# A change to a kernel

A Trainium2 kernel in raw Bass. Each change is traced through the code before it is run; then its result is given, and at the end why.

## The inputs

From the reference program:

~~~python
kernel_name = 'mk_adaln_d1_jaxref_r4_0b277d'
~~~

The reference program's inputs, by name, type and shape:

~~~text
L0_attn_x: float32 [2, 2048, 256]
L0_attn_W_q: float32 [256, 256]
L0_attn_b_q: float32 [256]
L0_attn_W_k: float32 [256, 256]
L0_attn_b_k: float32 [256]
L0_attn_W_v: float32 [256, 256]
L0_attn_b_v: float32 [256]
L0_attn_W_o: float32 [256, 256]
L0_attn_b_o: float32 [256]
L0_attn_W_s: float32 [256, 256]
L0_ffn_router_w: float32 [256, 8]
L0_ffn_router_b: float32 [8]
L0_ffn_w1: float32 [8, 256, 1024]
L0_ffn_b1: float32 [8, 1024]
L0_ffn_w2: float32 [8, 1024, 256]
L0_ffn_b2: float32 [8, 256]
L0_c: float32 [2, 256]
L0_wmod: float32 [256, 1536]
~~~

## The kernel

This version passes the check below. Parts that the changes do not touch are left out, as marked.

~~~python
from contextlib import ExitStack
import concourse.bass as bass
from concourse import mybir
F32 = mybir.dt.float32
BF16 = mybir.dt.bfloat16
I32 = mybir.dt.int32
U32 = mybir.dt.uint32
ALU = mybir.AluOpType
ACT = mybir.ActivationFunctionType
AX = mybir.AxisListType
P = 128
NB = 2
T = 2048
D = 256
# ... lines 15 to 18 left out
KT = T // P
NT = NB * KT
CH = 512
CT = CH // P
NCH = T // CH
EPS = 1e-5
# ... lines 25 to 30 left out
SPLIT = 3
# ... lines 32 to 34 left out
MROWS = KROWS + SPLIT
# ... lines 36 to 40 left out
ROUND = NBUF * KT
ROUNDS = G // NBUF - 1
TOPBIT = 29
class Link:
    def __init__(self, engine, sem):
        self.engine, self.sem = engine, sem
        self.base, self.round, self.per, self.n = 0, 0, 0, 0
    def loop(self, reg, per):
        self.base += self.n
        self.round, self.per, self.n = reg, per, 0
    def end(self, rounds):
        assert self.n == self.per, (self.n, self.per)
        self.base += rounds * self.per
        self.round, self.per, self.n = 0, 0, 0
    def __call__(self, ins):
        ins.then_inc(self.sem, 1)
        self.n += 1
        self.engine.wait_ge(self.sem, self.base + self.round * self.per + self.n)
def schedule():
    before = []
# ... lines 61 to 75 left out
def adaln_moe_block(nc, x, w_q, b_q, w_k, b_k, w_v, b_v, w_o, b_o, w_s, router_w, router_b,
                    w1, b1, w2, b2, c, w_mod, out):
    ctx = ExitStack()
    with ctx:
        ctx.enter_context(nc.allow_non_contiguous_dma("small columns of biases"))
        def sb(name, shape, dt=F32):
            return ctx.enter_context(nc.sbuf_tensor(name, shape, dt))
        def sem(name):
            return ctx.enter_context(nc.semaphore(name))
        q_parts = nc.dram_tensor("q_parts", (SPLIT, D, NB * T), BF16, kind="Internal").ap()
        k_parts = nc.dram_tensor("k_parts", (SPLIT, D, NB * T), BF16, kind="Internal").ap()
        m_dram = nc.dram_tensor("m_rows", (SPLIT * KT, P), BF16, kind="Internal").ap()
# ... lines 88 to 91 left out
        ident = sb("ident", [P, P])
        ident_bf = sb("ident_bf", [P, P], BF16)
        iota_i = sb("iota_i", [P, P], I32)
        mod_row = sb("mod_row", [P, NB, 4, D])
        mod_col = sb("mod_col", [P, 2, KD, NB])
        gbo = sb("gbo", [P, NB, D])
        wog = sb("wog", [P, NB, KD, D])
        rw_sb = sb("rw_sb", [P, KD, E])
        rb_row = sb("rb_row", [P, E])
        b1_col = sb("b1_col", [P, E * NF])
        b2_row = sb("b2_row", [P, E, D])
        rstd = sb("rstd", [P, NT])
        stats = sb("stats", [P, 2, CT, 6])
        mv = sb("mv", [P, NT, 2])
        nwt = sb("nwt", [P, 3, NT])
        v_all = sb("v_all", [P, NT, D])
        ao = sb("ao", [P, KT, NB * D])
        qp = sb("qp", [P, NBUF, T], BF16)
        kp = sb("kp", [P, NBUF, T], BF16)
        pt = sb("pt", [P, 2, T])
        v_st = sb("v_st", [P, 2, KT, 32])
        acc_sb = sb("acc_sb", [P, 512])
# ... lines 114 to 120 stand in the diff
        x_all = ao[:, :, :].rearrange("p a b -> p (a b)").rearrange("p (t d) -> p t d", d=D)
        h_t = [pt[:, i, 0:KD * CH].rearrange("p (k t) -> p k t", k=KD) for i in range(2)]
        x_rows = x.rearrange("b (t p) d -> p (b t) d", p=P)
        out_rows = out.rearrange("b (t p) d -> p (b t) d", p=P)
        h2_rows = h2_dram.rearrange("(t p) d -> p t d", p=P)
        link_dve_sem, link_act_sem, link_pool_sem = sem("dve_step"), sem("act_step"), sem("pool_step")
        def newton(v, link, y, var, root, tmp):
            link(v.reciprocal(y, root))
            link(v.tensor_tensor(tmp, y, y, ALU.mult))
            link(v.tensor_tensor(tmp, tmp, var, ALU.mult))
            link(v.tensor_scalar(tmp, tmp, -0.5, 1.5, ALU.mult, ALU.add))
            link(v.tensor_tensor(y, y, tmp, ALU.mult))
        links = {}
        chunks = NB * NCH
        pairs = chunks // 2
        with ExitStack() as s1:
            def sb1(name, shape, dt=F32):
                return s1.enter_context(nc.sbuf_tensor(name, shape, dt))
            wq_sb = sb1("wq_sb", [P, KD, D])
            ws_sb = sb1("ws_sb", [P, KD, D])
            wk_sb = sb1("wk_sb", [P, KD, D])
            wv_sb = sb1("wv_sb", [P, KD, D])
            wo_sb = sb1("wo_sb", [P, KD, D])
            wqt = sb1("wqt", [P, KD, D])
            wqs = sb1("wqs", [P, KD, D])
            wmod_sb = v_all[:].rearrange("p t d -> p (t d)")[:, 0:KD * 6 * D].rearrange("p (k n) -> p k n", k=KD)
            c_t = sb1("c_t", [P, 3, KD, NB])
            silu_b = sb1("silu_b", [P, KD, NB, P])
            bq_col = sb1("bq_col", [P, KD])
            bk_col = sb1("bk_col", [P, KD])
            bqs_col = sb1("bqs_col", [P, KD])
            bv_row = sb1("bv_row", [P, D])
            bo_row = sb1("bo_row", [P, D])
            b1_rows = sb1("b1_rows", [E * NF, P])
            unit = sb1("unit", [P, 4, CH])
            parts = sb1("parts", [P, 4, SPLIT, CH], BF16)
            x_in = [sem(f"x_in{b}") for b in range(NB)]
            w_in, c_in, wmod_in = sem("w_in"), sem("c_in"), sem("wmod_in")
# ... lines 159 to 164 stand in the diff
                @block.sync
                def _(sp):
                    for b in range(NB):
                        sp.dma_start(c_t[:, 0, :, b], c[b].rearrange("(k p) -> p k", p=P),
                                     allow_slow_non_contiguous=True).then_inc(c_in, 16)
                    sp.dma_start(wmod_sb, w_mod.rearrange("(k p) n -> p k n", p=P)).then_inc(wmod_in, 16)
                    for b in range(NB):
                        sp.dma_start(x_all[:, b * KT:(b + 1) * KT, :],
                                     x[b].rearrange("(t p) d -> p t d", p=P)).then_inc(x_in[b], 16)
                    sp.dma_start(b2_row[:].rearrange("p e d -> p (e d)"),
                                 b2.rearrange("e d -> (e d)").partition_broadcast(P)).then_inc(w_in, 16)
                    sp.dma_start(rb_row[:], router_b.partition_broadcast(P)).then_inc(w_in, 16)
                    sp.dma_start(rw_sb[:], router_w.rearrange("(k p) e -> p k e", p=P)).then_inc(w_in, 16)
                @block.gpsimd
                def _(pool):
                    nc.gpsimd.iota(iota_i[:], pattern=[[1, P]], base=P, channel_multiplier=-1).then_inc(iota_done, 1)
                    nc.gpsimd.memset(v_st[:, :, :, HD:32], 0.0).then_inc(link_pool_sem, 1)
# ... lines 182 to 187 stand in the diff
                    for dst, src in ((wq_sb, w_q), (ws_sb, w_s), (wk_sb, w_k), (wv_sb, w_v), (wo_sb, w_o)):
                        act.dma_start(dst[:], src.rearrange("(k p) n -> p k n", p=P)).then_inc(w_in, 16)
                    for dst, src in ((bq_col, b_q), (bk_col, b_k)):
                        act.dma_start(dst[:], src.rearrange("(k p) -> p k", p=P),
                                      allow_slow_non_contiguous=True).then_inc(w_in, 16)
                    for dst, src in ((bv_row, b_v), (bo_row, b_o)):
                        act.dma_start(dst[:], src.partition_broadcast(P)).then_inc(w_in, 16)
                    act.dma_start(b1_rows[:], b1.rearrange("e (f p) -> (e f) p", p=P)).then_inc(w_in, 16)
                    act.wait_ge(c_in, 32)
                    nc.scalar.activation(c_t[:, 1], c_t[:, 0], ACT.Exp, scale=-1.0).then_inc(exp_c, 1)
                    act.wait_ge(var_done, 1)
                    nc.scalar.activation(nwt[:, 1], nwt[:, 0], ACT.Sqrt).then_inc(root_done, 1)
                @block.vector
                def _(dve):
# ... lines 202 to 204 left out
                    link(v.tensor_scalar_add(c_t[:, 1], c_t[:, 1], 1.0))
                    link(v.reciprocal(c_t[:, 2], c_t[:, 1]))
                    link(v.tensor_tensor(c_t[:, 1], c_t[:, 0], c_t[:, 2], ALU.mult))
                    for k in range(KD):
                        for b in range(NB):
                            last = v.tensor_copy(silu_b[:, k, b, :], c_t[:, 1, k, b:b + 1].to_broadcast([P, P]))
                    last.then_inc(silu_done, 1)
                    dve.wait_ge(iota_done, 1)
                    v.tensor_scalar(ident[:], iota_i[:], float(P), None, ALU.is_equal).then_inc(ident_done, 1)
                    v.tensor_scalar(ident_bf[:], iota_i[:], float(P), None, ALU.is_equal).then_inc(ident_done, 1)
# ... lines 215 to 231 stand in the diff
                        for m, plus in ((0, 0.0), (1, 0.0), (2, 1.0), (3, 0.0)):
                            last = v.tensor_scalar_add(mod_row[:, b, m, :], src[:, m, :], plus)
                    link(last)
                    cols = bank(6)[:, 0:8].rearrange("p (m k b) -> p m k b", m=2, k=KD)
                    v.tensor_copy(mod_col[:, 0], cols[:, 0])
                    v.tensor_scalar_add(mod_col[:, 1], cols[:, 1], 1.0)
                    for b in range(NB):
                        for m in (0, 3):
                            g_row, size, sign = mod_row[:, b, m, :], stage_b[:, 0, 0:D], stage_b[:, 1, 0:D]
                            link(v.tensor_scalar(sign, g_row, 0.0, 2.0, ALU.is_ge, ALU.mult))
                            link(v.scalar_tensor_tensor(size, sign, -1.0, g_row, ALU.add, ALU.mult))
                            link(v.tensor_scalar(size, size, 0.25, None, ALU.max))
                            link(v.scalar_tensor_tensor(g_row, sign, -1.0, size, ALU.add, ALU.mult))
                    dve.wait_ge(w_in, 16 * 13)
                    for b in range(NB):
                        for k in range(KD):
                            v.tensor_tensor(wog[:, b, k, :], wo_sb[:, k, :], mod_row[:, b, 0, :], ALU.mult)
                        v.tensor_tensor(gbo[:, b, :], bo_row[:], mod_row[:, b, 0, :], ALU.mult)
# ... lines 250 to 257 left out
                    newton(v, link, rstd[:], nwt[:, 0], nwt[:, 1], nwt[:, 2])
                @block.tensor
                def _(pe):
# ... lines 261 to 268 left out
                    for m in range(2):
                        for mt in range(KD):
                            for k in range(KD):
                                at = m * D + mt * P
                                last = mm(bank(6)[:, (m * KD + mt) * NB:(m * KD + mt + 1) * NB], wmod_sb[:, k, at:at + P],
# ... lines 274 to 299 left out
            with nc.Block() as block:
                @block.sync
                def _(sp):
                    with sp.Fori(0, pairs) as i:
                        for par in range(2):
                            n = i * 2 + par
                            for u in range(4):
                                sp.wait_ge(low_done, n * 4 + (u + 5))
                                dst, rows = (q_parts, k_parts)[u // 2], (u % 2) * P
                                sp.dma_start(dst[:, rows:rows + P, bass.ds(n * CH, CH)].rearrange("s p t -> p s t"),
# ... lines 310 to 313 left out
                def _(dve):
                    link, v = links["dve"], nc.vector
                    dve.sem_inc(low_done, 4)
                    dve.sem_inc(v_out, 2)
                    def normalise(n, par):
                        dve.wait_ge(transposed, n + 1)
                        for t in range(CT):
                            at = n * CT + t
                            last = v.tensor_scalar(stage_a[:, par, t * D:(t + 1) * D], x_all[:, bass.ds(at, 1), :].squeeze(1),
                                                   mv[:, bass.ds(at, 1), 0:1].squeeze(1), rstd[:, bass.ds(at, 1)],
                                                   ALU.subtract, ALU.mult)
                        last.then_inc(xn_ready, 1)
                    def split(n):
                        for u in range(4):
                            dve.wait_ge(high_done, n * 4 + (u + 1))
                            link(v.tensor_tensor(unit[:, u], unit[:, u], parts[:, u, 0], ALU.subtract))
                            link(v.tensor_copy(parts[:, u, 1], unit[:, u]))
                            v.tensor_tensor(parts[:, u, 2], unit[:, u], parts[:, u, 1], ALU.subtract).then_inc(low_done, 1)
                            if u % 2:
                                half = u // 2
                                dve.wait_ge(v_full, n * 2 + (half + 3))
                                v.tensor_tensor(v_all[:, bass.ds(n * CT + half * 2, 2), :],
                                                bank(6 + half).rearrange("p (t d) -> p t d", d=D),
                                                bv_row[:].unsqueeze(1).broadcast_to([P, 2, D]), ALU.add).then_inc(v_out, 1)
                    normalise(0, 0)
                    normalise(1, 1)
                    with dve.Fori(0, pairs - 1) as i:
                        link.loop(i, 16)
                        for par in range(2):
                            normalise(i * 2 + (par + 2), par)
                            split(i * 2 + par)
                    link.end(pairs - 1)
                    for n in range(chunks - 2, chunks):
                        split(n)
                @block.gpsimd
                def _(pool):
                    with pool.Fori(0, pairs) as i:
                        for par in range(2):
                            n = i * 2 + par
                            for u in range(4):
                                pool.wait_ge(unit_out, n * 4 + (u + 5))
                                pool.wait_ge(stored[u], n * 16)
                                nc.gpsimd.tensor_copy(parts[:, u, 0], unit[:, u]).then_inc(high_done, 1)
                @block.scalar
                def _(act):
                    act.sem_inc(unit_out, 4)
                    def modulate(n, par):
                        act.wait_ge(transposed, n + 3)
                        act.wait_ge(v_full, n * 2)
                        for k in range(KD):
                            nc.scalar.activation(h_t[par][:, k, :], bank(k), ACT.Identity,
                                                 bias=mod_col[:, 0, k, bass.ds(n // NCH, 1)],
                                                 scale=mod_col[:, 1, k, bass.ds(n // NCH, 1)]).then_inc(ht_ready, 1)
                    def take_units(n):
                        for u in range(4):
# ... lines 369 to 381 left out
                def _(pe):
                    mm = nc.tensor.matmul
                    pe.sem_inc(transposed, 2)
                    pe.sem_inc(v_full, 2)
# ... lines 386 to 393 left out
                    def project(n, par):
# ... lines 395 to 402 left out
                        for half in range(2):
                            pe.wait_ge(v_out, n * 2 + (half + 1))
                            for t in range(2):
                                for k in range(KD):
                                    at = (half * 2 + t) * P
                                    last = mm(bank(6 + half)[:, t * D:(t + 1) * D], h_t[par][:, k, at:at + P],
# ... lines 409 to 418 left out
        with nc.Block() as block:
# ... lines 420 to 431 left out
            side_full, side_out = sem("side_full"), sem("side_out")
            pv_done, acc_out, v_staged = sem("pv_done"), sem("acc_out"), sem("v_staged")
            parts_made = sem("parts_made")
# ... lines 435 to 447 left out
            def fills_at(it, s):
                if isinstance(it, int):
                    at = s + it * ROUND
                    first = fills_until(at)
                    return [(first + j, f) for j, f in enumerate(steps[at])]
# ... lines 453 to 459 left out
            def _(sp):
# ... lines 461 to 464 left out
                def place_maxima(g, u, par, number):
# ... lines 466 to 468 left out
                    sp.dma_start(qp[KROWS:MROWS, u, :], m_dram.rearrange("(s q) c -> s (q c)", s=SPLIT)).then_inc(maxima_in[u], 16)
# ... lines 470 to 473 left out
                for b in range(NB):
                    first = 0 if b == 0 else H // NBUF - 1
                    rounds = H // NBUF - 1 if b == 0 else H // NBUF
                    with sp.Fori(0, rounds) as i:
                        for u in range(NBUF):
# ... lines 479 to 482 left out
                            load(u, bass.ds(h * HD, HD), slice(b * T, (b + 1) * T))
                for g in range(G - NBUF + 1, G):
                    place_maxima(g, g % NBUF, g % 2, where["m", g])
            @block.gpsimd
            def _(pool):
                def stage_v(b, h, par):
                    nc.gpsimd.tensor_copy(v_st[:, par, :, 0:HD],
                                          v_all[:, b * KT:(b + 1) * KT, bass.ds(h * HD, HD)]).then_inc(v_staged, 1)
                for h in range(2):
                    stage_v(0, h, h)
                for b in range(NB):
                    first = 2 if b == 0 else 0
                    with pool.Fori(0, (H - first) // 2) as i:
                        for par in range(2):
                            h = i * 2 + (first + par)
                            pool.wait_ge(pv_done, h * KT + (b * H - 1) * KT + 2)
                            stage_v(b, h, par)
            @block.scalar
            def _(act):
                act.sem_inc(scores_out, 2)
                act.sem_inc(acc_out, 1)
                def take_output(it, s):
                    act.wait_ge(pv_done, head_at(it, s) * KT + 2)
                    nc.scalar.copy(acc_sb[:], bank(4)).then_inc(acc_out, 1)
                def step(it, s):
                    kt = s % KT
                    y = head_at(it, s) * KT + kt
                    if kt == 1 and not (isinstance(it, int) and it * ROUND + s < KT):
                        take_output(it, s)
# ... lines 512 to 518 left out
            def _(dve):
                v = nc.vector
                dve.sem_inc(side_out, 3)
                def take(number, fill, g, src):
                    kind = fill[0]
                    dve.wait_ge(side_full, number + 1)
                    if kind == "max":
                        z, c = fill[1:]
                        h, qt = z // KT, z % KT
                        v.reduce_max(pmax[:, h % 2, qt * NCH + c:qt * NCH + c + 1], src, AX.X).then_inc(side_out, 1)
                        if qt == KT - 1 and c == NCH - 1:
                            dve.wait_ge(side_out, number + 4)
                            step0 = g * 6
                            v.tensor_reduce(negm[:], pmax[:, h % 2, :].rearrange("p (q c) -> p q c", c=NCH),
# ... lines 533 to 543 stand in the diff
                        o = src.rearrange("p (c j r) -> p c j r", c=NCH, j=NCH)
                        r = rec[:].rearrange("p (c j) -> p c j", c=NCH)
                        v.reciprocal(r, o[:, :, :, HD]).then_inc(out_steps, 1)
                        dve.wait_ge(out_steps, g + 1)
                        v.tensor_tensor(ao[:, :, bass.ds(g * HD, HD)].rearrange("p (j c) d -> p c j d", c=NCH),
                                        o[:, :, :, 0:HD], r.unsqueeze(3).broadcast_to([P, NCH, NCH, HD]),
                                        ALU.mult).then_inc(side_out, 1)
                out_steps = sem("out_steps")
                def step(it, s):
                    for j, (number, fill) in enumerate(fills_at(it, s)):
# ... lines 554 to 568 left out
            def _(pe):
                mm = nc.tensor.matmul
                pe.sem_inc(pv_done, 2)
                def fill_side(number, fill, rounds, dst):
                    pe.wait_ge(side_out, number + 1)
                    kind = fill[0]
                    if kind == "max":
                        z, c = fill[1:]
                        h, qt = z // KT, z % KT
                        if qt == 0 and c == 0:
                            pe.wait_ge(operands_in[h % NBUF], rounds * (16 * 12) + (h // NBUF + 1) * 16 * 12)
                        mm(dst, qp[0:KROWS, h % NBUF, qt * P:(qt + 1) * P], kp[0:KROWS, h % NBUF, c * CH:(c + 1) * CH],
# ... lines 581 to 588 stand in the diff
                            last = nc.tensor.transpose(dst[:, c * P:(c + 1) * P], acc_sb[:, c * P:(c + 1) * P], ident[:])
                        last.then_inc(side_full, 1)
                def scores(it, s, half):
                    kt, u = s % KT, (s // KT) % NBUF
                    g = head_at(it, s)
                    if kt == 0 and half == 0:
                        pe.wait_ge(maxima_in[u], it * 16 + (s // KT // NBUF + 1) * 16)
                    pe.wait_ge(scores_out, g * (2 * KT) + (2 * kt + half + 1))
                    for j in (2 * half, 2 * half + 1):
                        last = mm(bank(j), kp[0:MROWS, u, kt * P:(kt + 1) * P], qp[0:MROWS, u, j * CH:(j + 1) * CH],
# ... lines 599 to 611 left out
                def step(it, s):
# ... lines 613 to 615 left out
                    at = s + it * ROUND if known else s
                    def side(n):
                        for _ in range(n):
                            if fills:
                                j, (number, fill) = fills.pop(0)
                                fill_side(number, fill, rounds, bank_of(at, j))
# ... lines 622 to 625 left out
                    if not (known and at == 0):
# ... lines 627 to 635 left out
        with ExitStack() as s2:
            def sb2(name, shape, dt=F32):
                return s2.enter_context(nc.sbuf_tensor(name, shape, dt))
            logits = sb2("logits", [P, NT, E])
            routing = ExitStack()
            with routing:
# ... lines 642 to 662 left out
                b_of = lambda n: bass.ds(n // NCH, 1)
                with nc.Block() as block:
                    @block.sync
                    def _(sp):
                        def load(n, par):
                            sp.dma_start(a_rows[:, par], x_rows[:, bass.ds(n * CT, CT), :]).then_inc(x_back[par], 16)
                        def store(n, i, par):
                            sp.wait_ge(y_out, n * 2 + 2)
                            sp.dma_start(out_rows[:, bass.ds(n * CT, CT), :], a_rows[:, par]).then_inc(out_stored[par], 16)
                            sp.wait_ge(h2_ready, n + 1)
                            sp.dma_start(h2_rows[:, bass.ds(n * CT, CT), :], b_rows[:, par]).then_inc(h2_stored[par], 16)
# ... lines 674 to 678 left out
                        with sp.Fori(0, pairs - 1) as i:
                            for par in range(2):
                                store(i * 2 + par, i, par)
                                sp.wait_ge(out_stored[par], i * 16 + 16)
                                load(i * 2 + (par + 2), par)
                        for par in range(2):
                            store(chunks - 2 + par, pairs - 1, par)
                        for par in range(2):
                            sp.wait_ge(out_stored[par], 16 * pairs)
                            sp.wait_ge(h2_stored[par], 16 * pairs)
                    @block.gpsimd
                    def _(pool):
                        link = links["pool"] = Link(pool, link_pool_sem)
                        link.base = 3
                        def prepare(n, i, par):
                            pool.wait_ge(ao_turned, n + 1)
                            nc.gpsimd.tensor_copy(ao_c[:, par], ao[:, bass.ds((n % NCH) * CT, CT), bass.ds((n // NCH) * D, D)]
                                                  ).then_inc(ao_ready, 1)
                            pool.wait_ge(x_back[par], i * 16 + 16)
                            nc.gpsimd.tensor_tensor(a_rows[:, par], a_rows[:, par],
                                                    gbo[:, b_of(n), :].broadcast_to([P, CT, D]), ALU.add).then_inc(xb_ready, 1)
                        def modulate(n, par):
                            pool.wait_ge(xn2_ready, n + 1)
                            link(nc.gpsimd.tensor_tensor(b_rows[:, par], b_rows[:, par],
                                                         mod_row[:, b_of(n), 2, :].broadcast_to([P, CT, D]), ALU.mult))
                            nc.gpsimd.tensor_tensor(b_rows[:, par], b_rows[:, par],
                                                    mod_row[:, b_of(n), 1, :].broadcast_to([P, CT, D]), ALU.add).then_inc(h2_ready, 1)
                        prepare(0, 0, 0)
                        with pool.Fori(0, pairs - 1) as i:
                            link.loop(i, 2)
# ... lines 709 to 711 left out
                        link.end(pairs - 1)
# ... lines 713 to 716 left out
                    def _(act):
# ... lines 718 to 727 left out
                        def root(n, par):
                            act.wait_ge(var2_done, n + 1)
                            nc.scalar.activation(nwt[:, 1, par * CT:(par + 1) * CT], nwt[:, 0, par * CT:(par + 1) * CT],
# ... lines 731 to 744 left out
                    def _(dve):
                        link, v = links["dve"], nc.vector
                        dve.sem_inc(l_out, 2)
                        def add_x(n):
                            dve.wait_ge(xb_ready, n + 1)
                        def body(n, i, par, logits_of):
                            dve.wait_ge(xb_ready, n + 1)
                            for half in range(2):
                                dve.wait_ge(y_full, n * 2 + (half + 3))
                                rows = a_rows[:, par, half * 2:half * 2 + 2, :]
                                v.tensor_tensor(rows, bank(2 + half).rearrange("p (t d) -> p t d", d=D), rows,
                                                ALU.add).then_inc(y_out, 1)
                            dve.wait_ge(y_out, n * 2 + 2)
# ... lines 758 to 769 stand in the diff
                            dve.wait_ge(h2_stored[par], i * 16)
                            for t in range(CT):
                                last = v.tensor_scalar(b_rows[:, par, t, :], a_rows[:, par, t, :], mv[:, par * CT + t, 0:1],
                                                       rstd2[:, par, t:t + 1], ALU.subtract, ALU.mult)
                            last.then_inc(xn2_ready, 1)
                        def take_logits(n, par):
                            dve.wait_ge(l_full, n + 3)
                            v.tensor_tensor(logits[:, bass.ds(n * CT, CT), :],
                                            bank(6 + par)[:, 0:CT * E].rearrange("p (t e) -> p t e", e=E),
                                            rb_row[:].unsqueeze(1).broadcast_to([P, CT, E]), ALU.add).then_inc(l_out, 1)
                        body(0, 0, 0, lambda: None)
                        body(1, 0, 1, lambda: take_logits(0, 0))
                        with dve.Fori(1, pairs) as i:
                            link.loop(i - 1, 14)
# ... lines 784 to 786 left out
                        link.end(pairs - 1)
                        take_logits(chunks - 1, 1)
                    @block.tensor
                    def _(pe):
                        mm = nc.tensor.matmul
                        pe.sem_inc(ao_turned, 2)
                        pe.sem_inc(y_full, 2)
                        pe.sem_inc(h2_turned, 2)
                        pe.sem_inc(l_full, 2)
# ... lines 796 to 808 left out
                        def project(n, par):
                            pe.wait_ge(aot_ready, n * 2 + 2)
                            pe.wait_ge(y_out, n * 2)
                            for half in range(2):
                                for t in range(2):
                                    at = (half * 2 + t) * P
                                    for k in range(KD):
                                        last = mm(bank(2 + half)[:, t * D:(t + 1) * D], ao_t[:, par, k, at:at + P],
                                                  wog[:, b_of(n), k, :].squeeze(1), start=k == 0, stop=k == KD - 1)
# ... lines 818 to 840 left out
            peak = sb2("peak", [P, NT])
# ... lines 842 to 854 left out
            masks = sb2("masks", [P, 2, E, NT], BF16)
            restart = sb2("restart", [P, E, NT], BF16)
            run = sb2("run", [P, E, NT], BF16)
            ahead = sb2("ahead", [P, E, NT], BF16)
# ... lines 859 to 861 left out
            sel = sb2("sel", [P, E, NT], BF16)
            lane = sb2("lane", [P, E, NT])
            quarter = sb2("quarter", [P, E, NT])
            score_e = sb2("score_e", [P, E, NT])
            value = sb2("value", [P, E, NT, 5], BF16)
            in_quarter = sb2("in_quarter", [P, E, NT])
            placed = sb2("placed", [P, E, NT, CC, 5], BF16)
# ... lines 869 to 878 left out
            with nc.Block() as block:
                @block.gpsimd
                def _(pool):
                    g = nc.gpsimd
                    g.memset(ones_bf[:], 1.0)
                    g.iota(col_row[:], pattern=[[1, P]], base=0, channel_multiplier=0, allow_small_or_imprecise_dtypes=True)
                    g.iota(value[:, :, :, 0], pattern=[[0, E], [0, NT]], base=0, channel_multiplier=1,
                           allow_small_or_imprecise_dtypes=True)
                    g.iota(value[:, :, :, 1], pattern=[[0, E], [1, NT]], base=0, channel_multiplier=0,
                           allow_small_or_imprecise_dtypes=True)
                    g.memset(restart[:], 1.0).then_inc(link_pool_sem, 1)
                    links["pool"].n += 1
                    pool.wait_ge(link_pool_sem, links["pool"].base + links["pool"].n)
# ... lines 892 to 897 left out
                def _(dve):
# ... lines 899 to 903 left out
                    v.tensor_tensor(logits[:], logits[:], peak[:].unsqueeze(2).broadcast_to([P, NT, E]),
                                    ALU.subtract).then_inc(exps_in, 1)
# ... lines 906 to 908 left out
                    v.tensor_tensor(logits[:], logits[:], peak[:].unsqueeze(2).broadcast_to([P, NT, E]),
                                    ALU.mult).then_inc(score_done, 1)
# ... lines 911 to 914 left out
                    def probe(rounds):
                        v.tensor_scalar(above[:], by_row[:].rearrange("p a b -> p (a b)"), cand[:].bitcast(F32), None,
                                        ALU.is_ge, ALU.add, accum_out=count[:]).then_inc(counted, 1)
                        v.tensor_scalar(half_bit[:], bit[:], 0.5, None, ALU.mult)
                        dve.wait_ge(totalled, rounds + 1)
                        link(v.tensor_scalar(flip[:], bank(1)[:, 0:1], float(CAP), bit[:], ALU.is_lt, ALU.mult))
                        link(v.tensor_tensor(cand[:], cand[:], flip[:], ALU.bitwise_xor))
                    with dve.Fori(0, TOPBIT) as i:
                        link.loop(i, 3)
                        probe(i)
                        v.tensor_scalar(bit[:], bit[:], 0.5, None, ALU.mult)
                        link(v.tensor_tensor(cand[:], cand[:], half_bit[:], ALU.bitwise_xor))
                    link.end(TOPBIT)
# ... lines 928 to 933 left out
                    for i in range(SPLIT):
                        link(v.tensor_copy(value[:, :, :, 2 + i], score_e[:]))
                        if i < SPLIT - 1:
                            link(v.tensor_tensor(score_e[:], score_e[:], value[:, :, :, 2 + i], ALU.subtract))
# ... lines 938 to 944 left out
                    def count_ahead(mask):
                        link(v.tensor_tensor_scan(flat(run[:]), flat(restart[:]), flat(mask), 0.0, ALU.mult, ALU.add))
                        v.tensor_tensor(ahead[:], run[:], mask, ALU.subtract).then_inc(prefix_in, 1)
# ... lines 948 to 952 left out
                    link(v.tensor_scalar(need[:], bank(3)[:, 0:E], -1.0, float(CAP), ALU.mult, ALU.add))
                    order = lambda b: b[:, 0:E * NT].rearrange("p (e t) -> p e t", e=E)
                    link(v.tensor_tensor(sel[:], order(bank(4)), need[:].unsqueeze(2).broadcast_to([P, E, NT]), ALU.is_lt))
                    link(v.tensor_tensor(sel[:], sel[:], eq, ALU.mult))
                    link(v.tensor_tensor(sel[:], sel[:], gt, ALU.add))
                    count_ahead(sel[:])
                    dve.wait_ge(prefix_out, 2)
                    place = bank(5)[:, 0:E * NT]
                    q2, l2 = flat(quarter[:]), flat(lane[:])
                    link(v.tensor_scalar(q2, place, float(P), None, ALU.is_ge))
                    for j in range(2, CC):
                        link(v.scalar_tensor_tensor(q2, place, float(j * P), q2, ALU.is_ge, ALU.add))
                    link(v.tensor_scalar(l2, q2, -float(P), 1.0, ALU.mult, ALU.add))
                    link(v.tensor_tensor(l2, place, l2, ALU.add))
                    link(v.tensor_tensor(l2, l2, flat(sel[:]), ALU.mult))
                    link(v.tensor_scalar_add(l2, l2, -1.0))
                    for j in range(CC):
                        link(v.tensor_scalar(in_quarter[:], quarter[:], float(j), None, ALU.is_equal))
                        last = v.tensor_tensor(placed[:, :, :, j, :].rearrange("p e t v -> p (e t) v"),
                                               value[:].rearrange("p e t v -> p (e t) v"),
                                               flat(in_quarter[:]).unsqueeze(2).broadcast_to([P, E * NT, 5]), ALU.mult)
# ... lines 974 to 976 left out
                    dve.sem_inc(list_out, 2)
                    with dve.Fori(0, E // 2) as i:
                        for par in range(2):
                            for g8 in range(4):
                                dve.wait_ge(listed, i * 8 + (par * 4 + g8 + 1))
                                for t in range(8):
                                    last = v.tensor_scalar(one_hot[:, g8 % 2, t, :], col_row[:],
                                                           lane[:, bass.ds(i * 2 + par, 1), g8 * 8 + t], None, ALU.is_equal)
                                last.then_inc(hot, 1)
                            dve.wait_ge(listed, i * 8 + (par * 4 + 6))
                            v.tensor_copy(lists[:, bass.ds(i * 2 + par, 1), :, :].rearrange("p o c v -> p (o c v)"),
                                          bank(6 + par)[:, 0:CC * 5]).then_inc(list_out, 1)
                    dve.wait_ge(list_out, E + 2)
                    link(v.tensor_scalar(token_f[:], lists[:, :, :, 1], float(P), None, ALU.mult))
                    link(v.tensor_tensor(token_f[:], token_f[:], lists[:, :, :, 0], ALU.add))
# ... lines 992 to 994 left out
                    link(v.tensor_tensor(gate[:], lists[:, :, :, 2], lists[:, :, :, 3], ALU.add))
                    link(v.tensor_tensor(gate[:], gate[:], lists[:, :, :, 4], ALU.add))
                @block.tensor
                def _(pe):
# ... lines 999 to 1008 left out
                    for m in range(2):
                        for i in range(2):
                            at = (m * 2 + i) * P
                            last = nc.tensor.transpose(bank(2).bitcast(BF16)[:, at:at + P], masks2[:, m, i * P:(i + 1) * P], ident_bf[:])
                    last.then_inc(masks_turned, 1)
                    flat = lambda a: a.rearrange("p e t -> p (e t)")
                    for j, mask in enumerate((masks[:, 1], sel[:])):
# ... lines 1016 to 1019 left out
                        mm(bank(4 + j)[:, 0:E * NT], ones_bf[:], flat(ahead[:]), start=True, stop=False)
                        mm(bank(4 + j)[:, 0:E * NT], below[:], flat(mask), start=False, stop=True).then_inc(prefix_out, 1)
                    pe.sem_inc(listed, 2)
                    pe.wait_ge(placed_ready, 1)
                    with pe.Fori(0, E // 2) as i:
                        for par in range(2):
                            pe.wait_ge(list_out, i * 2 + (par + 1))
                            for g8 in range(4):
                                pe.wait_ge(hot, i * 8 + (par * 4 + g8 + 1))
                                for t in range(8):
                                    tile = g8 * 8 + t
                                    last = mm(bank(6 + par)[:, 0:CC * 5], one_hot[:, g8 % 2, t, :],
                                              placed[:, bass.ds(i * 2 + par, 1), tile, :, :].rearrange("p o c v -> p (o c v)"),
                                              start=tile == 0, stop=tile == NT - 1)
# ... lines 1034 to 1046 left out
            def experts(engine, body, link=None, per=0):
                with engine.Fori(0, E // 2 - 1) as i:
                    if link:
                        link.loop(i, per)
                    for par in range(2):
                        body(i * 2 + par, i, par, True)
                if link:
                    link.end(E // 2 - 1)
                for par in range(2):
                    body(E - 2 + par, E // 2 - 1, par, False)
            with nc.Block() as block:
                @block.sync
                def _(sp):
                    def body(e, i, par, more):
                        if more:
                            sp.wait_ge(eo_full, e * CC + CC)
                            sp.dma_start(w1_sb[par], w1_v[bass.ds(e + 2, 1)].squeeze(0)).then_inc(weights_in[par], 16)
                            sp.dma_start(w2_sb[par], w2_v[bass.ds(e + 2, 1)].squeeze(0)).then_inc(weights_in[par], 16)
                    experts(sp, body)
                @block.gpsimd
                def _(pool):
                    def gather(e, par):
                        pool.wait_ge(gather_set, e + 1)
                        for cc in range(CC):
                            nc.gpsimd.indirect_dma_start(
                                tok_rows[:, par, cc, :], None, h2_dram,
                                bass.IndirectOffsetOnAxis(ap=gather_at[:, par, cc:cc + 1], axis=0)).then_inc(rows_in[par], 16)
                    gather(0, 0)
                    gather(1, 1)
                    def body(e, i, par, more):
                        if more:
                            pool.wait_ge(tok_turned, e + 1)
                            gather(e + 2, par)
                        pool.wait_ge(scatter_set, e + 1)
                        pool.wait_ge(added, e * (16 * CC))
                        for cc in range(CC):
                            pool.wait_ge(contrib_ready, e * CC + (cc + 1))
                            nc.gpsimd.indirect_dma_start(
                                out_flat, bass.IndirectOffsetOnAxis(ap=scatter_at[:, par, cc:cc + 1], axis=0),
                                contrib[:, cc, :], None, compute_op=ALU.add).then_inc(added, 16)
                    experts(pool, body)
                    pool.wait_ge(added, E * 16 * CC)
                @block.scalar
                def _(act):
                    act.sem_inc(hid_out, 2)
                    def body(e, i, par, more):
                        for f in range(NF):
                            act.wait_ge(hid_full, e * NF + (f + 1))
                            nc.scalar.activation(hid[:, f, :], bank(2 + f % 2), ACT.Relu,
                                                 bias=b1_col[:, bass.ds(e * NF + f, 1)]).then_inc(hid_out, 1)
                    experts(act, body)
                @block.vector
                def _(dve):
                    link, v = links["dve"], nc.vector
                    dve.sem_inc(eo_out, CC)
# ... lines 1102 to 1105 left out
                    def set_gather(e, par):
                        v.tensor_copy(gather_at[:, par, :].unsqueeze(1), token[:, bass.ds(e, 1), :]).then_inc(gather_set, 1)
                    def body(e, i, par, more):
                        dve.wait_ge(added, e * (16 * CC))
                        v.tensor_copy(scatter_at[:, par, :].unsqueeze(1), token[:, bass.ds(e, 1), :]).then_inc(scatter_set, 1)
# ... lines 1111 to 1113 left out
                        for cc in range(CC):
                            last = v.tensor_scalar(gb_tok[:, cc, :], mod_row[:, 0, 3, :],
                                                   second[:, 0, bass.ds(e, 1), cc], None, ALU.mult)
                        link(last)
                        for cc in range(CC):
                            last = v.scalar_tensor_tensor(gb_tok[:, cc, :], mod_row[:, 1, 3, :],
                                                          second[:, 1, bass.ds(e, 1), cc], gb_tok[:, cc, :], ALU.mult, ALU.add)
# ... lines 1121 to 1123 left out
                        for cc in range(CC):
                            dve.wait_ge(eo_full, e * CC + (cc + 1))
                            ins = v.tensor_tensor(contrib[:, cc, :], bank(4 + cc)[:, 0:D],
                                                  b2_row[:, bass.ds(e, 1), :].squeeze(1), ALU.add)
                            ins.then_inc(eo_out, 1)
                            dve.wait_ge(eo_out, e * CC + (cc + 1 + CC))
                            v.scalar_tensor_tensor(contrib[:, cc, :], contrib[:, cc, :], gate[:, bass.ds(e, 1), cc],
                                                   gb_tok[:, cc, :], ALU.mult, ALU.mult).then_inc(contrib_ready, 1)
# ... lines 1132 to 1182 left out
~~~

## The check

Each version is built for the chip and then run in the instruction-level simulator with its race detector on. The run must end, and the outputs must be finite and agree with the reference within bounds. A version can fail by a data race, a semaphore race, a deadlock, NaN or inf, wrong values, a read of memory that it has not written, or a refusal by the build. The simulator fills memory that was never written with NaN and refuses most reads of bytes that still belong to an earlier tile. The race detector takes semaphore waits and drains, with what follows from them, as order. Queue order serves between TensorE's matmuls and transposes, except in the row-tile case below; on another engine it does not order a compute instruction's write after an earlier compute instruction's read, whatever the distance. It also counts as data races, when nothing orders them, two engines on one PSUM bank and 32-partition quadrant, reads included; two matmuls from different row tiles of one tiling mode into one bank and quadrant; and two Pool instructions in which different Q7 cores both read or both write the same 16 partitions, the cores being counted from each operand's start partition. A wait on an engine's compute instruction covers its earlier compute instructions. Most reads of SBUF or PSUM bytes last written under another tensor's name are refused, padding included.

## Change 1, to the kernel above

~~~diff
--- before.py
+++ after.py
@@ -114,7 +114,7 @@
         rec = sb("rec", [P, CT * NCH])
         pmax = sb("pmax", [P, 2, KT * NCH])
         negm = sb("negm", [P, KT])
-        msp = sb("msp", [P, SPLIT, KT], BF16)
+        msp = sb("msp", [P, P], BF16)
         m_t = sb("m_t", [SPLIT * KT, 2, P], BF16)
         stage_a = sb("stage_a", [P, 2, CT * D])
         stage_b = sb("stage_b", [P, 2, CT * D])
@@ -159,6 +159,7 @@
             iota_done, ident_done = sem("iota_done"), sem("ident_done")
             exp_c, silu_done = sem("exp_c"), sem("silu_done")
             mods_full, wqt_full, wqt_out, wqs_full = (sem(n) for n in ("mods_full", "wqt_full", "wqt_out", "wqs_full"))
+            x_stats, stats_done = sb1("x_stats", [P, NT, 6]), sem("stats_done")
             var_done, root_done = sem("var_done"), sem("root_done")
             b1_full = sem("b1_full")
             with nc.Block() as block:
@@ -182,6 +183,7 @@
                     pool.wait_ge(link_pool_sem, 1)
                     nc.gpsimd.memset(v_st[:, :, :, HD:HD + 1], 1.0).then_inc(link_pool_sem, 1)
                     pool.wait_ge(link_pool_sem, 2)
+                    nc.gpsimd.memset(msp[:], 0.0)
                     nc.gpsimd.memset(kp[KROWS:P, :, :], 1.0).then_inc(link_pool_sem, 1)
                 @block.scalar
                 def _(act):
@@ -215,17 +217,20 @@
                     for b in range(NB):
                         dve.wait_ge(x_in[b], 16)
                         with dve.Fori(0, KT // 4) as i:
-                            link.loop(i, 2)
                             for t in range(4):
                                 at = i * 4 + (b * KT + t)
-                                last = v.bn_stats(stats[:, 0, t, :], x_all[:, bass.ds(at, 1), :].rearrange("p o d -> p (o d)"))
-                            link(last)
-                            for t in range(4):
-                                at = i * 4 + (b * KT + t)
-                                last = v.bn_aggr(mv[:, bass.ds(at, 1), :].rearrange("p o d -> p (o d)"), stats[:, 0, t, :])
-                            link(last)
-                        link.end(KT // 4)
-                    v.tensor_scalar_add(nwt[:, 0], mv[:, :, 1], EPS).then_inc(var_done, 1)
+                                last = v.bn_stats(x_stats[:, bass.ds(at, 1), :].squeeze(1), x_all[:, bass.ds(at, 1), :].squeeze(1))
+                            last.then_inc(stats_done, 1)
+                    dve.wait_ge(stats_done, NT // 4)
+                    half_mean, half_sum = x_stats[:, :, 1:5:3], x_stats[:, :, 2:6:3]
+                    mean, var, tmp = mv[:, :, 0], nwt[:, 0], nwt[:, 2]
+                    v.tensor_tensor(mean, half_mean[:, :, 0], half_mean[:, :, 1], ALU.add)
+                    v.tensor_tensor(tmp, half_mean[:, :, 0], half_mean[:, :, 1], ALU.subtract)
+                    link(v.tensor_tensor(var, half_sum[:, :, 0], half_sum[:, :, 1], ALU.add))
+                    v.tensor_scalar(mean, mean, 0.5, None, ALU.mult)
+                    v.tensor_tensor(tmp, tmp, tmp, ALU.mult)
+                    link(v.tensor_scalar(var, var, 1.0 / D, EPS, ALU.mult, ALU.add))
+                    v.scalar_tensor_tensor(var, tmp, 0.25, var, ALU.mult, ALU.add).then_inc(var_done, 1)
                     dve.wait_ge(mods_full, 1)
                     for b in range(NB):
                         src = bank(2 * b, 2).rearrange("p (m d) -> p m d", d=D)
@@ -533,11 +538,11 @@
                                             AX.X, ALU.max, negate=True).then_inc(parts_made, 1)
                             for i in range(SPLIT):
                                 dve.wait_ge(parts_made, step0 + (2 * i + 1))
-                                cut = v.tensor_copy(msp[:, i, :], negm[:])
+                                cut = v.tensor_copy(msp[:, i * KT:(i + 1) * KT], negm[:])
                                 cut.then_inc(parts_made, 1)
                                 if i < SPLIT - 1:
                                     dve.wait_ge(parts_made, step0 + (2 * i + 2))
-                                    v.tensor_tensor(negm[:], negm[:], msp[:, i, :], ALU.subtract).then_inc(parts_made, 1)
+                                    v.tensor_tensor(negm[:], negm[:], msp[:, i * KT:(i + 1) * KT], ALU.subtract).then_inc(parts_made, 1)
                     elif kind == "m":
                         v.tensor_copy(m_t[:, fill[1] % 2, :], src.bitcast(BF16)[0:SPLIT * KT, 0:P]).then_inc(side_out, 1)
                     else:
@@ -581,8 +586,7 @@
                            start=True, stop=True).then_inc(side_full, 1)
                     elif kind == "m":
                         pe.wait_ge(parts_made, rounds * (NBUF * 6) + (fill[1] + 1) * 6)
-                        nc.tensor.transpose(dst.bitcast(BF16)[0:SPLIT * KT, 0:P],
-                                            msp[:].rearrange("p i q -> p (i q)"), ident_bf[:]).then_inc(side_full, 1)
+                        nc.tensor.transpose(dst.bitcast(BF16)[:, 0:P], msp[:], ident_bf[:]).then_inc(side_full, 1)
                     else:
                         pe.wait_ge(acc_out, rounds * NBUF + fill[1] + 2)
                         for c in range(NCH):
@@ -758,12 +762,12 @@
                             for t in range(CT):
                                 last = v.bn_stats(stats[:, par, t, :], a_rows[:, par, t, :])
                             link(last)
+                            logits_of()
                             for t in range(CT):
                                 last = v.bn_aggr(mv[:, par * CT + t, :], stats[:, par, t, :])
                             link(last)
                             var, root, tmp = (nwt[:, j, par * CT:(par + 1) * CT] for j in range(3))
                             v.tensor_scalar_add(var, mv[:, par * CT:(par + 1) * CT, 1], EPS).then_inc(var2_done, 1)
-                            logits_of()
                             dve.wait_ge(root2_done, n + 1)
                             newton(v, link, rstd2[:, par, :], var, root, tmp)
                             dve.wait_ge(h2_turned, n + 1)
~~~

### Trace

1. The hunks, in order.
- a. `msp` goes from [P, SPLIT, KT] to [P, P] bf16, 96 to 256 bytes per partition.
- b. New SBUF tensor `x_stats` [P, NT, 6] fp32 (32×6×4 = 768 bytes) and new semaphore `stats_done`.
- c. New Pool `memset(msp[:], 0.0)` before the `kp` memset, with no increment.
- d. The first statistics loop writes `x_stats`, loses `link.loop`, both `link(last)` calls, `link.end` and `bn_aggr`, and increments `stats_done`. Seven DVE instructions then form `mean` = `mv[:, :, 0]`, `var` = `nwt[:, 0]` and `tmp` = `nwt[:, 2]`.
- e. The `msp` slices become `[:, i*KT:(i+1)*KT]`.
- f. The "m" transpose reads all of `msp` and writes 128 partitions of `dst`.
- g. `logits_of()` moves up, between the `bn_stats` link and `bn_aggr`.

2. Hunks a and b, space. Growth is 160 + 768 bytes per partition. The total cannot be formed, because several allocations and constants are left out. The sum is skipped.

3. Hunk c, the memset's neighbours on Pool. Before it stands `pool.wait_ge(link_pool_sem, 2)`, which covers both `v_st` memsets. After it comes the `kp[KROWS:P]` memset, which writes another tensor and increments `link_pool_sem` to 3. Does the rule on Q7 cores apply, since `kp` starts at partition KROWS and `msp` at 0? KROWS is left out, and so is whether the rule needs the same bytes or only the same partitions. In the passing code the unwaited `iota` stands beside a `v_st` memset, but both start at partition 0, so that pair settles nothing. This stays open as a possible race, not a shown one. The count of `link_pool_sem` is unchanged, so `link.base = 3` still holds.

4. Hunk d, counts. KT = 16 and NT = 32. Each batch runs KT // 4 = 4 trips. For b = 0, trip 0 writes `x_stats` rows 0–3 and trip 3 rows 12–15. For b = 1, trip 0 writes rows 16–19 and trip 3 rows 28–31. One increment per trip gives 8 = NT // 4. `dve.wait_ge(stats_done, 8)` is met only by the last increment, and a wait on an engine's compute instruction covers its earlier compute instructions. All 32 rows are written under the name `x_stats` before any read. The trips write disjoint rows, and what the removed links guarded, the reuse of `stats[:, 0]` and the reads by and after `bn_aggr`, is gone.

5. Link bookkeeping. Without `loop` and `end`, `link.round` and `per` stay 0 and `n` continues from the three `c_t` links, 3, to 4 and 5. The next `link.loop(i, 16)` folds `n` into `base`. The waits equal the increments issued, so no deadlock arises here.

6. Shapes. `1:5:3` selects columns 1 and 4, and `2:6:3` selects 2 and 5. Each `[:, :, j]` view is [128, 32] with step 6, all operands start at partition 0 in SBUF, and DVE may use them. On the six-value layout of `bn_stats` the Trainium skill does not say. If these are two means and two sums of squared deviations over 128 elements each, the mean is (m0+m1)/2 and the variance (S0+S1)/256 + (m0−m1)²/4, which the code computes. `mv[:, :, 1]` is no longer written here. The printed `normalise` reads only `mv[..., 0:1]`.

7. The seven instructions, labelled:
- I1 writes `mean`.
- I2 writes `tmp`.
- I3 writes `var`, linked, so the wait covers I1 to I3.
- I4 `tensor_scalar(mean, mean, 0.5, ...)`, no wait.
- I5 `tensor_tensor(tmp, tmp, tmp, ALU.mult)`, no wait.
- I6 `link(tensor_scalar(var, var, 1.0 / D, EPS, ...))`, whose wait covers I4 to I6.
- I7 reads `tmp` and `var`, writes `var`, increments `var_done`.

Does I4 read `mean` stale? The Trainium skill, "VectorE: DVE Perf Modes", warns that the drain after an operation does not make a same-engine read after write safe. The link on I3 stands between I1 and I4, and between I2 and I5. I7 reads I5 and I6 after the link on I6. I4, I5 and I6 touch three disjoint regions. Every pair is closed by a wait.

8. After I7. ACT waits `var_done >= 1` and reads `nwt[:, 0]`, writing `nwt[:, 1]`. `newton` later overwrites `nwt[:, 2]`, which I7 read. Between them, `link(last)` after the `mod_row` adds waits on a later DVE instruction and covers I7. The wait for `root_done` lies in lines left out.

9. Hunks e and f. Columns 0–15, 16–31 and 32–47 hold the same bytes as the old `p (i q)` view. The `parts_made` waits are unchanged: 1, then 2 and 3, 4 and 5, with six increments per head. Columns 48–127 are written only by the Pool memset, under the name `msp`, so the wider read finds zeros. Is the memset ordered before the DVE copies and the PE read two blocks later? The later `kp` memset carries an increment, and `kp`'s ones rows are consumed by PE in the same later block with no printed wait on `link_pool_sem`. How a block's end orders engines is not printed. The memset has the same position as that write and no printed line shows it unordered.

10. The wider PSUM write. `dst` now receives [128, 128] bf16, 256 bytes per partition in one bank, on four quadrants instead of two. Is another engine on quadrants 2 and 3 of that bank? `fill_side` opens with `pe.wait_ge(side_out, number + 1)` for every kind, and the "max" and output fills already write all 128 partitions of `dst` under that wait. The output runs are of even length from a 4-byte boundary, the form that the Trainium skill, "PSUM — Partial Sum Buffer", gives as landing correctly. DVE still reads rows 0–47 only, which hold the transposed columns 0–47.

11. Hunk g. `take_logits(n)` waits `l_full >= n + 3` and is called from `body(n + 1)`. Does the earlier position close a cycle? It was already ahead of the `root2_done` wait and `xn2_ready` of chunk n+1. It now also precedes `var2_done` of chunk n+1. Logits of chunk n need `xn2_ready` n+1 from the previous body, Pool's `modulate`, and PE's work. A cycle needs a queue that waits on `var2_done >= n + 2` before the logits path, and ACT's `root` is that candidate. If ACT runs `root(n+1)` before it evacuates the turned h2 of chunk n, DVE waits for `l_full`, PE waits for ACT and ACT waits for `var2_done`. For n = 0: `body(1)` waits `l_full >= 3` before raising `var2_done` to 2. In the passing order DVE raises `var2_done` before it waits on `l_full`, which allows either ACT order. ACT's schedule (lines 731–744) and PE's are left out, so this cannot be decided. `take_logits` has no link, so the count of 14 per trip holds. It touches `logits`, `rb_row` and banks 6 and 7, none shared with `stats` or `mv`.

12. Weighing. No printed line shows a fault. The riskiest new access is PE's full-width read of `msp` with its four-quadrant PSUM write, closed by the memset, the `parts_made` wait and `pe.wait_ge(side_out, number + 1)`. Three risks rest on unseen lines: the cycle of step 11, the core mapping of step 3 and the layout of step 6. The forecast is a pass.

Verdict before the run: it passes the check (chance of passing: 62 in 100).

### Result

The version failed with a data race.

~~~text
RaceCondition: Serialization hazard (Pool instruction with Q7 core 6 writing SBUF partitions 96-111 then Pool instruction with Q7 core 0 writing SBUF partitions 96-111): the earlier instruction is Pool instruction #9 and engine Pool is only synchronized with Pool instructions through #8 when the current instruction issues; two Q7 cores both reading, or both writing, the same 16 SBUF partitions at the same time can corrupt data and hang the Pool engine (seen on trn2 hardware). Make the Pool engine wait for the earlier instruction's completion before it issues the current one.
Earlier instruction:
I-67 :  PL Memset wait:S[pool_step]>=2 out=[dt.bfloat16@msp_set:[[128, 128], [1, 128]]] mode=Const constant=0 
Current instruction:
I-68 :  PL Memset out=[dt.bfloat16@kp_set+786432:[[8192, 32], [1, 8192]]] mode=Const constant=16256  update:S[pool_step]++1
~~~

## Trying a fix

Step 3 left this pair open; the message settles it. Earlier instruction #9 is `memset(msp[:], 0.0)`, 128 partitions from 0, so core 6 writes partitions 96-111. The current one is the `kp[KROWS:P]` memset, 32 partitions at offset 786432 with rows of 8192, hence from partition 96; counted from there, core 0 writes 96-111. `pool.wait_ge(link_pool_sem, 2)` covers Pool only through #8, and the added `msp` memset stands after it without an increment. A repair can put a Pool wait or an explicit drain between the two. Moving the `msp` memset ahead of the second `v_st` memset lets the existing wait for 2 cover it and leaves `link.base = 3` true; a new increment would shift that count.

~~~diff
--- before.py
+++ after.py
@@ -182,7 +182,7 @@
                     nc.gpsimd.memset(v_st[:, :, :, HD:32], 0.0).then_inc(link_pool_sem, 1)
                     pool.wait_ge(link_pool_sem, 1)
+                    nc.gpsimd.memset(msp[:], 0.0)
                     nc.gpsimd.memset(v_st[:, :, :, HD:HD + 1], 1.0).then_inc(link_pool_sem, 1)
                     pool.wait_ge(link_pool_sem, 2)
-                    nc.gpsimd.memset(msp[:], 0.0)
                     nc.gpsimd.memset(kp[KROWS:P, :, :], 1.0).then_inc(link_pool_sem, 1)
                 @block.scalar
~~~

The wait for 2 now covers the `msp` memset before the `kp` memset issues. The `msp` and `v_st` memsets both start at partition 0, so each core keeps its own 16 partitions, and their bytes are disjoint. Every count on `link_pool_sem` stays. The patch brings little risk; what remains is a fault hidden so far, chiefly the cycle through ACT's left-out order in step 11 or the `bn_stats` layout. A pass is the likelier outcome. Chance of passing: 80 in 100.

The patched version passed the check.

The run confirms the cause and the order: the existing wait for 2 covers the moved `msp` memset, which cures the fault, though the patched version was not run on a chip. No hunk of the change is given up, no count moves, and the printed lines show no other place to mend. The feared cycle and `bn_stats` layout caused no failure, but no hunk was tested alone.

## Why change 1 failed

The deciding rule comes from the check's description: two Pool instructions race when nothing orders them and different Q7 cores write the same 16 partitions, the cores being counted from each operand's start partition. Shared bytes are not required. Before the change, `pool.wait_ge(link_pool_sem, 2)` stood directly before the `kp` memset and covered everything earlier on Pool.

The message says that such overlap can corrupt data and hang the Pool engine, and that this was seen on trn2 hardware.

The trace in hindsight. Step 3 reached the pair and left it open: "KROWS is left out, and so is whether the rule needs the same bytes or only the same partitions." The first half is true. The second is false, because the check's description says "different Q7 cores both read or both write the same 16 partitions, the cores being counted from each operand's start partition": it speaks of partitions, not bytes.

The exact value of KROWS was not needed. For any KROWS of 16 or more, the `kp` memset's core 0 shares partitions with a higher core of the full-width `msp` memset. The code also hinted at it: `pool.wait_ge(link_pool_sem, 2)` separates memsets of two different tensors, `v_st` and `kp`.

Step 12 then stated "No printed line shows a fault", which is false, since the two printed memsets have no wait between them. It also counts the core mapping of step 3 among the risks that "rest on unseen lines", although the check's description gives that mapping. The lines doubted in steps 6 and 11 stand unchanged in the patched version, which passed. The counts in steps 1, 4 and 9 hold.

To carry over. When a Pool instruction is inserted beside another with no wait or explicit drain between them, compare start partitions: under this check, two outputs, or two inputs, race even on different tensors when different cores, counted from each start (0 and 96 here), fall on the same 16 partitions. A wait that seems to guard unrelated tensors can mark such a pair, and an insertion after it is uncovered.
